# A change to a kernel

A Trainium2 kernel in raw Bass. Each change is traced through the code before it is run; then its result is given, and at the end why.

## The inputs

The reference program's inputs, by name, type and shape:

~~~text
L0_attn_x_bld: float32 [2, 1024, 128]
L0_attn_Wq: float32 [128, 16, 64]
L0_attn_Wkv_down: float32 [128, 32]
L0_attn_Wk_up: float32 [32, 16, 64]
L0_attn_Wv_up: float32 [32, 16, 64]
L0_attn_Wout: float32 [16, 64, 128]
L0_ffn_base_W: float32 [128, 128]
L0_ffn_base_b: float32 [128]
L0_ffn_shared_A: float32 [16, 128]
L0_ffn_shared_B: float32 [128, 16]
L0_ffn_routed_A: float32 [6, 16, 128]
L0_ffn_routed_B: float32 [6, 128, 16]
L0_ffn_router_W: float32 [6, 128]
L0_ffn_router_b: float32 [6]
L0_c: float32 [2, 128]
L0_wmod: float32 [128, 768]
L1_attn_in_proj_w: float32 [384, 128]
L1_attn_in_proj_b: float32 [384]
L1_attn_out_w: float32 [128, 128]
L1_attn_out_b: float32 [128]
L1_ffn_norm_w: float32 [128]
L1_ffn_w_macro: float32 [4, 128]
L1_ffn_w_micro: float32 [4, 2, 128]
L1_ffn_w1: float32 [8, 256, 128]
L1_ffn_w2: float32 [8, 128, 256]
L1_c: float32 [2, 128]
L1_wmod: float32 [128, 768]
~~~

## The kernel

This version passes the check below. Parts that the changes do not touch are left out, as marked.

~~~python
from contextlib import ExitStack
import numpy as np
import concourse.bass as bass
from concourse import mybir
F32 = mybir.dt.float32
F16 = mybir.dt.float16
BF16 = mybir.dt.bfloat16
ALU = mybir.AluOpType
ACT = mybir.ActivationFunctionType
AX = mybir.AxisListType
P = 128
B, L, D = 2, 1024, 128
T = B * L
NT = T // P
CH = 512
NC = T // CH
H0, C0, HD0 = 16, 32, 64
GR = 4
NG = B * H0 // GR
QB = L // P
# ... lines 21 to 37 left out
FILLS = [(j, i, h) for j in range(GR) for i in range(QB) for h in range(1 + (i >= 4))]
NF = len(FILLS)
SHARE = [4, 5, 4, 6, 6, 4, 4, 5, 5, 5, 0, 0]
assert sum(SHARE) == NF and len(SHARE) == SUB
TURN = SUB - 3
Q_LOTS = [(0, 1), (1, 2), (2, GR), (GR, NG)]
FFN_NORMS = [(n, c) for ns, h in (((3, 4), 0), ((3, 4), 1), ((5,), 0), ((5,), 1)) for n in ns
             for c in (2 * h, 2 * h + 1)]
UNITS = 2 * NC * E1
# ... lines 47 to 53 stand in the diff
def fills_of(k):
    return list(range(sum(SHARE[:k]), sum(SHARE[:k + 1])))
def later_q_of(k):
    return LATER_Q[2 * k:2 * k + 2]
def program(nc, a, out):
    with ExitStack() as ctx:
        def sb(name, shape, dt=F32):
            return ctx.enter_context(nc.sbuf_tensor(name, shape, dt))
        def sem(name):
            return ctx.enter_context(nc.semaphore(name))
        bank = [ctx.enter_context(nc.psum_tensor(f"bank{i}", [P, CH], F32)) for i in range(2)]
        stT = ctx.enter_context(nc.psum_tensor("stT", [P, 2, 2 * CH], F32))
        bankY = ctx.enter_context(nc.psum_tensor("bankY", [P, CH], F32))
        bankM = ctx.enter_context(nc.psum_tensor("bankM", [P, CH], F32))
        quad = [stT[:, i // 2, (i % 2) * CH:(i % 2 + 1) * CH] for i in range(4)]
        identf = sb("identf", [P, P])
# ... lines 70 to 77 left out
        rstd = sb("rstd", [P, T])
        hT = sb("hT", [P, T])
        cT = sb("cT", [P, 2, B])
# ... lines 81 to 85 left out
        NR = R0 * (E0 + 1)
        bwT = sb("bwT", [P, D])
        downT = sb("downT", [P, NR])
        up = sb("up", [NR, D])
        rw = sb("rw", [P, E0])
        rb = sb("rb", [P, E0])
        bb = sb("bb", [P, 1])
        earlier = sb("earlier", [P, E0, E0])
# ... lines 94 to 100 left out
        ga2 = sb("ga2", [P, B])
# ... lines 102 to 105 left out
        spread = sb("spread", [104, E1, P], F16)
        attn = ExitStack()
        def sa(name, shape, dt=F32):
            return attn.enter_context(nc.sbuf_tensor(name, shape, dt))
        wqT = sa("wqT", [HD0, H0, D])
        wkT = sa("wkT", [HD0, H0, C0])
        wvT = sa("wvT", [HD0, H0, C0])
# ... lines 113 to 124 stand in the diff
        probs = sa("probs", [P, 2, 2, 2 * CH])
        part_max = sa("part_max", [P, 2, GR, QB])
        row_max = sa("row_max", [P, GR * QB])
        neg_max = sa("neg_max", [GR * QB, P], F16)
        y_raw = x_rows[:, 0:NT // 2, :].rearrange("p (c n) d -> p c (n d)", c=2)
        ln_sum = x_rows[:, NT // 2:NT, :].rearrange("p (c n) d -> p c (n d)", c=2)
        y_part = hT[:, L:L + 2 * CH].rearrange("p (v t) -> p v t", v=2)
        q_stage = [probs[:, r, 0, 0:CH] for r in range(2)]
        inv_sum = sa("inv_sum", [P, 2, CH])
        y_n = sa("y_n", [P, 2, CH])
# ... lines 135 to 142 left out
        wx = sb("wx", [P, NT, NR])
        wxT = sb("wxT", [NR, T])
        lowr = sb("lowr", [NR, 2, CH])
        ffn = sb("ffn", [P, 2, CH])
# ... lines 147 to 156 left out
        w2 = sb("w2", [P, E1 * F1])
        w1h = sb("w1h", [P, 2, E1 * F1], F16)
        w2h = sb("w2h", [P, 2, E1 * F1], F16)
# ... lines 160 to 164 left out
        S = {n: sem(n) for n in (
            "c_loaded", "w_attn_loaded", "ident_step", "consts", "csil_step", "silu_ready", "mod_product", "mod_ready",
            "gate_step", "x_turned", "xT_ready", "qk_product", "qk_ready", "vo_product", "vo_ready", "lat_product",
            "lat_hi", "lat_ready", "latO_product", "latO_ready", "q_product", "q_hi_ready", "q_lo_ready", "q_staged", "q_lo_later",
            "scores_ready", "max_taken", "row_max_ready", "max_turned", "neg_max_ready", "max_placed",
            "st_ready", "exp_done", "masked", "pv_done", "y_done", "ln_done", "y_copied", "y_moved", "inv_ready", "y_n_ready",
            "vo_now_ready", "pool_passed", "proj_done", "x_updated", "out_turned", "out_rows", "stored")}
        x_loaded = [sem(f"x_loaded{c}") for c in range(NC)]
        q_placed = [sem(f"q_placed{i}") for i in range(len(Q_LOTS))]
        N = {n: sem("n_" + n) for n in ("mean", "centred", "squared", "var", "ln", "rstd", "scaled", "h")}
        W = {n: sem("w_" + n) for n in (
            "small_loaded", "w12_loaded", "consts_b", "logits", "logit_ready", "exp_in", "exp_out", "weights_ready",
            "wx_turned", "wxT_ready", "low_product", "low_ready", "ffn_product", "ffn_ready", "x_ffn",
# ... lines 178 to 182 left out
        E = {n: sem("e_" + n) for n in (
            "xn_scaled", "xn", "xn_hi", "xn_lo", "logits", "exp_in", "exp_out", "weights_ready", "cw_turned", "c_hi", "c_lo", "pre", "act",
# ... lines 185 to 189 left out
        def steps(eng, body):
# ... lines 191 to 195 left out
            body(5, 1, 1, 0)
            with eng.Fori(6, 8) as s:
                body(s, 1, 1, 1)
            body(8, None, 1, 1)
            body(9, None, None, 1)
        def norm_count(k, name, v):
            if k >= 3 and name in ("squared", "var", "ln", "rstd"):
                return NC * 3 + FFN_NORMS.index((k, v - 1)) + 1
            return NC * k + (2 if name == "h" and k == 3 else 0) + v
        LAST = NG
        def next_half(u):
            g = u // HALF + 1
            return (g // 2, g % 2, u % HALF) if 0 <= u and g < 4 else (0, 0, -1)
        def need(eng, s, v):
            if not isinstance(v, int) or v > 0:
# ... lines 211 to 221 left out
        def shifted_pieces(c):
            b, at = c // 2, (c % 2) * CH
            if at == 0:
# ... lines 225 to 233 stand in the diff
            return quad[2 + c % 2] if k < 5 else (bankM, bank[1])[c % 2][:]
        h2_count = sum(len(shifted_pieces(c)) for c in range(NC))
        kT = sq
        oT = rstd
        z = hT
        @block.sync
        def _(sp):
            for c in range(NC):
# ... lines 242 to 254 left out
            for dst, name in ((bwT, "bwT"), (downT, "downT"), (up, "up"), (rw, "rw"), (bb, "bb"), (wqkv, "wqkv"),
# ... lines 256 to 272 left out
            sp.wait_ge(S["x_updated"], 2 * NG)
            sp.dma_start(w1[:], a["w1"]).then_inc(W["w12_loaded"], 16)
            sp.dma_start(w2[:], a["w2"]).then_inc(W["w12_loaded"], 16)
# ... lines 276 to 278 left out
            sp.wait_ge(S["stored"], 16 * NC)
        @block.gpsimd
        def _(pool):
            pool.memset(identf[:], 0.0).then_inc(S["ident_step"], 1)
# ... lines 283 to 325 left out
            def body(s, bm, be, bp):
# ... lines 327 to 329 left out
                if isinstance(s, int) and s == LAST:
                    pool.wait_ge(S["vo_ready"], 1)
                    pool.memset(wx[:, :, 0:R0], 1.0).then_inc(W["consts_b"], 1)
                def normalise(c, g):
# ... lines 334 to 337 left out
                    pool.tensor_tensor(y_n[:, c, :], y_raw[:, c, :], inv_sum[:, c, :], ALU.mult)\
                        .then_inc(S["y_n_ready"], 1)
                for k in range(SUB):
                    if isinstance(s, int) and s == 0:
# ... lines 342 to 361 left out
                        normalise(0, s - 1)
                if bp is not None:
                    pool.wait_ge(S["proj_done"], 2 * (s - 1))
            steps(pool, body)
            pool.wait_ge(S["x_updated"], 2 * NG)
            pool.memset(cT16[0:96, :], 0.0).then_inc(W["consts_b"], 1)
            pool.wait_ge(N["h"], norm_count(2, "h", h2_count))
            pool.wait_ge(W["k_biased"], NC)
            def window(j, stage):
                if stage(2):
                    i, q = stage(2)
                    need(pool, W["v_product"], i - 1)
                    pool.sem_inc(S["pool_passed"], 1)
                    pool.tensor_copy(hwin[:, q, :], hT[:, bass.ds(i * P, P)]).then_inc(W["hwin_ready"], 1)
                if stage(0):
# ... lines 377 to 380 left out
                    for w in range(2):
                        pool.tensor_tensor(kx[:, q, w],
                                           kT[:, bass.ds(i * P + w * WIN, WIN)].unsqueeze(1).broadcast_to(shape),
                                           head_of[:].unsqueeze(2).broadcast_to(shape), ALU.mult)\
                            .then_inc(W["k_ready"], 1)
            windows(pool, window)
            for u in range(UNITS):
# ... lines 388 to 390 left out
                pool.tensor_tensor(h2, h2, cw[:, u % AHEAD, :].unsqueeze(1).broadcast_to([P, 2, CH]), ALU.mult)\
                    .then_inc(E["hid_w"], 1)
        @block.tensor
        def _(pe):
            mm = pe.matmul
            pe.wait_ge(S["ident_step"], 5)
            for c in range(NC):
                pe.wait_ge(x_loaded[c], 16)
                for i in range(4):
                    m = pe.transpose(quad[c][:, i * P:(i + 1) * P], x_rows[:, 4 * c + i, :], identf[:])
# ... lines 401 to 403 left out
            for l in range(2):
                for j in range(6):
                    m = mm(bankM[:, (6 * l + j) * B:(6 * l + j + 1) * B], wmod[:, l, j * D:(j + 1) * D],
                           csil[:, 2, l * B:l * B + B], start=True, stop=True)
            m.then_inc(S["mod_product"], 1)
            def mean(k, c):
                if k == 0:
                    pe.wait_ge(S["xT_ready"], c + 1)
                elif k == 1:
                    pe.wait_ge(S["x_updated"], NG if c < 2 else 2 * NG)
                    if c == 0:
# ... lines 415 to 421 stand in the diff
                    pe.wait_ge(N["centred"], norm_count(k, "centred", c - 1))
                mm(mean_bank(k, c), mean_w[:], xT[:, c * CH:(c + 1) * CH], start=True, stop=True)\
                    .then_inc(N["mean"], 1)
            def var(k, c):
                pe.wait_ge(N["squared"], norm_count(k, "squared", c + 1))
                if k in (0, 3, 4) and (k or c >= 2):
                    pe.wait_ge(N["ln"], norm_count(k, "ln", c + 1) - 2)
                if k == 5 and c % 2 == 0:
                    pe.wait_ge(E["c_lo"], NC + c)
                if k == 5 and c % 2:
                    pe.wait_ge(E["z"], c + 1)
                mm(var_bank(k, c), mean_w[:], sq[:, c * CH:(c + 1) * CH], start=True, stop=True)\
                    .then_inc(N["var"], 1)
            for c in range(NC):
                mean(0, c)
                if c:
                    var(0, c - 1)
            var(0, NC - 1)
            pe.wait_ge(S["w_attn_loaded"], 16 * 7)
            for h in range(H0):
                m = mm(bank[0][:, h * C0:(h + 1) * C0], wqT[:, h, :], wkT[:, h, :], start=True, stop=True)
            m.then_inc(S["qk_product"], 1)
            for g in range(H0 // GR):
                for j in range(GR):
                    h = GR * g + j
                    m = mm(bank[1][C0 * j:C0 * j + C0, g * D:(g + 1) * D], wvT[:, h, :], wo[:, h, :],
# ... lines 448 to 451 left out
            def latents(c):
                pe.wait_ge(N["h"], norm_count(0, "h", c + 1))
                if c >= 2:
                    pe.wait_ge(S["lat_ready"], c - 1)
                mm(bank[c % 2][0:96, :], wkv[:].rearrange("p r c -> p (r c)"), hT[:, c * CH:(c + 1) * CH],
                   start=True, stop=True).then_inc(S["lat_product"], 1)
            def queries(g, c):
# ... lines 459 to 464 left out
                mm(quad[n % 4], qk[:, (g % GR) * P:(g % GR + 1) * P],
                   hT[:, b * L + c * CH:b * L + (c + 1) * CH], start=True, stop=True).then_inc(S["q_product"], 1)
            latents(0)
            latents(1)
            pe.wait_ge(N["ln"], norm_count(0, "ln", NC))
# ... lines 470 to 473 left out
            for i in range(NT):
                m = mm(bankY[:, i * C0:(i + 1) * C0], hT[:, i * P:(i + 1) * P], wkv[:, 0, :], start=True, stop=True)
            m.then_inc(S["latO_product"], 1)
            def logits0(h):
# ... lines 478 to 490 stand in the diff
                def fill(f):
                    j, i, half = FILLS[f]
                    n = NF * s + f
                    if first and f < 2:
                        if f == 0:
                            pe.wait_ge(S["lat_ready"], NC)
# ... lines 497 to 501 left out
                    o = bank[f % 2]
                    m = mm(o[:, 0:width], q_st[0:96, bass.ds(GR * s + j, 1), i * P:(i + 1) * P]
                           .rearrange("p o t -> p (o t)"),
                           lat[0:96, bm * L + half * CH:bm * L + half * CH + width], start=True, stop=not diag)
                    if diag:
                        m = mm(o[:, width - P:width], identb[:], maskb[:], start=False, stop=True)
                    m.then_inc(S["scores_ready"], 1)
                def turn_max():
# ... lines 510 to 512 left out
                    pe.transpose(bankM[0:GR * QB, 0:P], row_max[:], identf[:]).then_inc(S["max_turned"], 1)
# ... lines 514 to 527 left out
                def values(k, g, bg, part):
# ... lines 529 to 531 left out
                    if part == 0:
# ... lines 533 to 536 left out
                        if segs[0][0] == 0 and not (isinstance(g, int) and g == 0 and k == 0):
# ... lines 538 to 540 left out
                    for x in range(2):
                        m = mm(bankY[64 * x:64 * x + 64, q0:CH], latO[:, bg * QB + kb, :],
# ... lines 543 to 545 left out
                def project(c):
                    pe.wait_ge(S["y_n_ready"], 2 * (s - 2) + c + 1)
                    if c == 0:
                        pe.wait_ge(S["vo_now_ready"], s - 1)
                        if be is not None:
                            pe.wait_ge(S["neg_max_ready"], s if bm is not None else NG)
                    else:
                        pe.wait_ge(S["x_updated"], 2 * (s - 2) + 1)
                    mm(bankM[:, :], vo_now[:], y_n[:, c, :], start=True, stop=True).then_inc(S["proj_done"], 1)
                if bm is not None:
                    lots = {0: [0], 1: [1], 4: [3]}.get(s, []) if isinstance(s, int) else [2] if bm == 0 else []
                    for i in lots:
                        pe.wait_ge(q_placed[i], 16 * 3 * GR)
                if be is not None and isinstance(s, int) and s == 1:
                    pe.wait_ge(S["q_staged"], 2 * NG - 2)
                    pe.wait_ge(S["latO_ready"], 1)
                for k in range(SUB if bm is not None or be is not None else 5):
# ... lines 563 to 570 stand in the diff
                    if before and before[2] is None:
                        before = None
                    work = []
# ... lines 574 to 577 left out
                    if before:
                        work += [lambda: values(*before, 0), lambda: values(*before, 1)]
# ... lines 580 to 588 left out
                        w()
                    for f in fl[done:]:
                        fill(f)
# ... lines 592 to 634 stand in the diff
            ffn_out(3)
            mean(2, 2)
            mean(2, 3)
            var(2, 2)
            var(2, 3)
            pe.wait_ge(W["pchain"], 14)
            mm(bank[0][:, 2 * P:2 * P + 1], owT[:], bqkv[:, 2:3], start=True, stop=True)\
                .then_inc(W["bias_product"], 1)
            for c in range(NC):
                pe.wait_ge(N["h"], norm_count(2, "h", (3, 3, h2_count, h2_count)[c]))
                need(pe, W["k_biased"], c - 1)
                mm((bankY, bankM)[c % 2][:], wqkv[:, D:2 * D], hT[:, c * CH:(c + 1) * CH], start=True, stop=True)\
                    .then_inc(W["k_product"], 1)
            def out_product(c):
                pe.wait_ge(W["o_ready"], 4 * (c + 1))
                if c >= 2:
                    pe.wait_ge(W["att_ready"], c - 1)
                mm(bank[c % 2][:], owT[:], oT[:, c * CH:(c + 1) * CH], start=True, stop=True)\
                    .then_inc(W["att_product"], 1)
            def window(j, stage):
                if stage(1):
# ... lines 656 to 659 left out
                    for w in range(2):
                        m = mm(quad[q][WIN * w:WIN * w + WIN, :], qw[:, q, WIN * w:WIN * w + WIN],
                               kx[:, q, w].rearrange("p h k -> p (h k)"), start=True, stop=True)
                    m.then_inc(W["s_product"], 1)
                if stage(0):
                    i, q = stage(0)
                    need(pe, W["q_ready"], i)
                    mm(bank[0][:, 0:P], wqkv[:, 0:D], hT[:, bass.ds(i * P, P)], start=True, stop=True)\
                        .then_inc(W["q_product"], 1)
                if stage(3):
# ... lines 670 to 672 left out
                    for r in range(NH // 2):
                        m = pe.transpose(quad[2 + q][:, r * P:(r + 1) * P],
# ... lines 675 to 706 left out
            def logits(k, h):
                pe.wait_ge(E["xn"], NC * k + 2 * h + 2)
# ... lines 709 to 713 left out
            def turn_weights(k, c):
                pe.wait_ge(E["weights_ready"], 2 * k + c // 2 + 1)
                if c % 2:
                    pe.wait_ge(E["c_lo"], NC * k + c)
# ... lines 718 to 727 left out
            def first_product(u):
# ... lines 729 to 741 left out
                mm(bankY[:], spread[:, e, :], cT16[:, cs], start=True, stop=True).then_inc(E["cb"], 1)
            def second_product(u):
                q, e = u // E1, u % E1
                pe.wait_ge(E["hid_lo"], u + 1)
                if e == 0:
                    need(pe, E["z"], q - 1)
                    if q in (3, 5):
                        pe.wait_ge(N["ln"], norm_count(5, "ln", q - 1))
# ... lines 750 to 770 left out
            pe.wait_ge(N["ln"], norm_count(4, "ln", NC))
# ... lines 772 to 789 left out
        def _(act):
            A = nc.scalar.activation
            act.preload_act_table_set("natural_log_exp_and_others")
            act.wait_ge(S["c_loaded"], 64)
            A(csil[:, 0, :], cT[:].rearrange("p l b -> p (l b)"), ACT.Exp, scale=-1.0).then_inc(S["csil_step"], 1)
            for c in range(NC):
                act.wait_ge(S["x_turned"], c + 1)
                A(xT[:, c * CH:(c + 1) * CH], quad[c], ACT.Copy).then_inc(S["xT_ready"], 1)
            def square(k, c):
                if k <= 3:
                    act.wait_ge(N["centred"], norm_count(k, "centred", c + 1))
                elif k == 4:
                    act.wait_ge(N["h"], norm_count(3, "h", c + 1))
                else:
                    act.wait_ge(E["z"], c + 1)
                cs = slice(c * CH, (c + 1) * CH)
                A(sq[:, cs], (xc if k <= 3 else z)[:, cs], ACT.Square).then_inc(N["squared"], 1)
            def inv_root(k, c):
                cs, eps = slice(c * CH, (c + 1) * CH), int(k > 3)
                act.wait_ge(N["var"], norm_count(k, "var", c + 1))
                A(rstd[:, cs], var_bank(k, c), ACT.Ln, bias=epsc[:, eps:eps + 1]).then_inc(N["ln"], 1)
                act.wait_ge(N["ln"], norm_count(k, "ln", c + 1))
                A(rstd[:, cs], rstd[:, cs], ACT.Exp, scale=-0.5).then_inc(N["rstd"], 1)
            for c in range(NC):
                square(0, c)
                if c:
                    inv_root(0, c - 1)
            inv_root(0, NC - 1)
            act.wait_ge(S["qk_product"], 1)
            A(qk[:], bank[0][:], ACT.Copy, scale=HD0 ** -0.5).then_inc(S["qk_ready"], 1)
            def latents(c):
                act.wait_ge(S["lat_product"], c + 1)
                A(lat[0:96, c * CH:(c + 1) * CH], bank[c % 2][0:96, :], ACT.Copy).then_inc(S["lat_hi"], 1)
            def queries(g, c):
                n = 2 * g + c
                act.wait_ge(S["q_product"], n + 1)
                A(q_hi[g // GR][:, g % GR, c * CH:(c + 1) * CH], quad[n % 4], ACT.Copy).then_inc(S["q_hi_ready"], 1)
                if n >= 2:
                    need(act, S["q_lo_later"], n - 3)
                    A(q_stage[n % 2], quad[n % 4], ACT.Copy).then_inc(S["q_staged"], 1)
# ... lines 830 to 833 left out
            latents(2)
            latents(3)
            def exp_logits0(h):
# ... lines 837 to 842 stand in the diff
                    act.wait_ge(S["q_lo_later"], 2 * NG - 2)
                def exps(k):
                    n = SUB * (s - 1) + k
                    c, segs = TILES[k % NTL]
                    width = segs[1][2] + CH - segs[1][1]
                    for x in range(2):
                        act.wait_ge(S["st_ready"], 2 * n + x + 1)
                        if x == 0 and not (isinstance(s, int) and s == 1 and k < 2):
                            act.wait_ge(S["pv_done"], n - 1)
                        A(probs[:, k % 2, x, 0:width], stT[:, x, 0:width], ACT.Exp).then_inc(S["exp_done"], 1)
                def logs(pair, c, g):
                    act.wait_ge(S["y_copied"], 4 * g + 2 * pair + c + 1)
                    if pair == 0 and not (isinstance(g, int) and g == 0):
                        act.wait_ge(S["y_n_ready"], 2 * (g - 1) + c + 1)
                    for x in range(2):
                        j = 2 * pair + x
                        A(y_raw[C0 * j:C0 * j + C0, c, :], y_part[64 * x:64 * x + C0, c, :], ACT.Copy)\
                            .then_inc(S["y_moved"], 1)
                        A(ln_sum[C0 * j:C0 * j + C0, c, :], y_part[64 * x + C0:64 * x + 2 * C0, c, :], ACT.Ln)\
                            .then_inc(S["ln_done"], 1)
                    if pair == 1:
                        act.wait_ge(S["ln_done"], 8 * g + (6 if c == 0 else 8))
                        if not (isinstance(g, int) and g == 0):
                            act.wait_ge(S["y_n_ready"], 2 * (g - 1) + c + 1)
                        A(inv_sum[:, c, :], ln_sum[:, c, :], ACT.Exp, scale=-1.0).then_inc(S["inv_ready"], 1)
# ... lines 868 to 878 stand in the diff
                        if k == 2:
                            logs(0, 0, s - 1)
                        if k == NTL:
                            logs(0, 1, s - 1)
                        if k == NTL + 2:
                            logs(1, 0, s - 1)
# ... lines 885 to 922 stand in the diff
            ffn_out(3)
            square(2, 2)
# ... lines 925 to 930 stand in the diff
                A(kT[:, c * CH:(c + 1) * CH], (bankY, bankM)[c % 2][:], ACT.Identity, bias=bqkv[:, 1:2])\
                    .then_inc(W["k_biased"], 1)
            def window(j, stage):
                if stage(2):
# ... lines 935 to 937 left out
                    A(pw[:, q], sub[:, q], ACT.Exp).then_inc(W["exp_ready"], 1)
                if stage(0):
# ... lines 940 to 942 left out
                    A(qw[:, q, :], bank[0][:, 0:P], ACT.Identity, bias=bq_s[:], scale=HD1 ** -0.5)\
                        .then_inc(W["q_ready"], 1)
                if stage(3):
# ... lines 946 to 948 left out
                    A(pT[:, q], quad[2 + q][:], ACT.Copy).then_inc(W["pT_ready"], 1)
                    act.wait_ge(W["v_product"], i + 1)
                    A(vw[:, q].rearrange("p w c -> p (w c)"), bank[1][:, 0:2 * P], ACT.Copy)\
# ... lines 952 to 954 left out
            for c in range(NC):
# ... lines 956 to 958 left out
                A(ffn[:, c % 2, :], bank[c % 2][:], ACT.Identity, bias=ob_v[:]).then_inc(W["att_ready"], 1)
            def xn_high(k, c):
                act.wait_ge(E["xn"], NC * k + c + 1)
                if k:
                    act.wait_ge(E["pre"], E1 * (c + 1))
                A(xnh[:, 0, c * CH:(c + 1) * CH], xc[:, c * CH:(c + 1) * CH], ACT.Copy).then_inc(E["xn_hi"], 1)
            def exp_logits(k, h):
                act.wait_ge(E["exp_in"], 2 * k + h + 1)
                A(pr[:, 0:NT // 2], lg[:, 0:NT // 2], ACT.Exp).then_inc(E["exp_out"], 1)
            def weights_high(k, c):
                act.wait_ge(E["cw_turned"], NC * k + c + 1)
                A(cT16[0:E1, c * CH:(c + 1) * CH], bankM[0:E1, :], ACT.Copy).then_inc(E["c_hi"], 1)
# ... lines 971 to 996 left out
            for u in range(UNITS):
# ... lines 998 to 1016 left out
                A(cw[:, u % AHEAD, :], bankY[:], ACT.Copy).then_inc(E["cw"], 1)
                act.wait_ge(E["pre"], u + 1)
                need(act, E["hid_lo"], u - AHEAD + 1)
                A(hid[:, u % AHEAD, :], stT[:, u % 2, :], ACT.Silu, scale=1.0 / UP).then_inc(E["act"], 1)
            rows_out(NC - 1)
        def add_ffn(dve, V, c):
            dve.wait_ge(W["ffn_ready"], c + 1)
            cs = slice(c * CH, (c + 1) * CH)
            V.scalar_tensor_tensor(out=xT[:, cs], in0=ffn[:, c % 2, :], scalar=mod[:, 0, 5, c // 2:c // 2 + 1],
                                   in1=xT[:, cs], op0=ALU.mult, op1=ALU.add).then_inc(W["x_ffn"], 1)
# ... lines 1027 to 1032 left out
        def _(dve):
# ... lines 1034 to 1045 left out
            def centre(k, c):
                cs = slice(c * CH, (c + 1) * CH)
                dve.wait_ge(N["mean"], norm_count(k, "mean", c + 1))
                V.tensor_tensor(xc[:, cs], xT[:, cs], mean_bank(k, c), ALU.subtract).then_inc(N["centred"], 1)
# ... lines 1050 to 1062 left out
            def modulate(k, c):
                l, sh, sc = ((0, 0, 1), (0, 3, 4), (1, 0, 1), (1, 3, 4))[k]
                cs, b = slice(c * CH, (c + 1) * CH), c // 2
                dve.wait_ge(N["rstd"], norm_count(k, "rstd", c + 1))
                V.scalar_tensor_tensor(out=xc[:, cs], in0=xc[:, cs], scalar=mod[:, l, sc, b:b + 1],
                                       in1=rstd[:, cs], op0=ALU.mult, op1=ALU.mult).then_inc(N["scaled"], 1)
                dve.wait_ge(N["scaled"], norm_count(k, "scaled", c + 1))
                for to, at, m in shifted_pieces(c) if k == 2 else [(c * CH, c * CH, CH)]:
                    V.tensor_scalar(hT[:, to:to + m], xc[:, at:at + m], mod[:, l, sh, b:b + 1], None, ALU.add)\
                        .then_inc(N["h"], 1)
# ... lines 1073 to 1075 left out
            V.tensor_copy(vo[:].rearrange("p g d -> p (g d)"), bank[1][:]).then_inc(S["vo_ready"], 1)
# ... lines 1077 to 1094 left out
            V.tensor_copy(latO[:, :, 0:C0], bankY[:].rearrange("p (n c) -> p n c", c=C0)).then_inc(S["latO_ready"], 1)
# ... lines 1096 to 1102 left out
            def route0(h, step):
                ts, n = slice(h * NT // 2, (h + 1) * NT // 2), NT // 2
                l, p, w = lg[:, ts, 0:E0], pr[:, ts, 0:E0], wts[:, ts, 0:E0]
                m, total, r = st[:, 0, ts, 0:1], st[:, 4, ts, 0:1], rank[:, ts, 0:E0]
                g = gt[:, ts].rearrange("p t (e f) -> p t e f", e=E0)
                q = eq[:, ts].rearrange("p t (e f) -> p t e f", e=E0)
                wide = [P, n, E0, E0]
                if step == 0:
                    dve.wait_ge(W["logits"], h + 1)
                    both(V.tensor_tensor(l, (bank[0][:], quad[2])[h][:, 0:n * E0].rearrange("p (t e) -> p t e", e=E0),
                                         rb[:].unsqueeze(1).broadcast_to([P, n, E0]), ALU.add))
                    both(V.tensor_reduce(m, l.unsqueeze(2), AX.X, ALU.max))
                    V.tensor_tensor(l, l, m.broadcast_to([P, n, E0]), ALU.subtract).then_inc(W["exp_in"], 1)
                if step == 1:
                    dve.wait_ge(W["exp_out"], h + 1)
                    both(V.tensor_reduce(m, p.unsqueeze(2), AX.X, ALU.add))
                    both(V.reciprocal(m, m))
                    both(V.tensor_tensor(p, p, m.broadcast_to([P, n, E0]), ALU.mult))
                if step == 2:
                    dve.wait_ge(W["pchain"], 14)
                    other, own = p.unsqueeze(2).broadcast_to(wide), p.unsqueeze(3).broadcast_to(wide)
                    both(V.tensor_tensor(g, other, own, ALU.is_gt), V.tensor_tensor(q, other, own, ALU.is_equal))
                    both(V.tensor_tensor(q, q, earlier[:].unsqueeze(1).broadcast_to(wide), ALU.mult))
                    both(V.tensor_tensor(g, g, q, ALU.add))
                if step == 3:
                    both(V.tensor_reduce(r, g, AX.X, ALU.add))
                    both(V.tensor_scalar(r, r, 1.5, None, ALU.is_lt))
                    both(V.tensor_tensor(w, p, r, ALU.mult))
                    both(V.tensor_reduce(total, w.unsqueeze(2), AX.X, ALU.add))
                if step == 4:
                    both(V.tensor_scalar(total, total, 1e-6, None, ALU.add))
                    both(V.reciprocal(total, total))
                    both(V.tensor_tensor(w, w, total.broadcast_to([P, n, E0]), ALU.mult))
# ... lines 1136 to 1141 stand in the diff
                    width = min(CH, (i + 1) * P - half * CH)
                    dve.wait_ge(S["scores_ready"], NF * s + f + 1)
                    V.tensor_reduce(part_max[:, half, j, i:i + 1], bank[f % 2][:, 0:width], AX.X, ALU.max)\
                        .then_inc(S["max_taken"], 1)
                def copy_y(pair, c, g):
                    v = 4 * g + 2 * pair + c
                    dve.wait_ge(S["pv_done"], SUB * g + NTL * pair + (2 if c == 0 else NTL))
                    if not (isinstance(g, int) and v < 2):
                        dve.wait_ge(S["ln_done"], 2 * (v - 1))
                        dve.wait_ge(S["y_moved"], 2 * (v - 1))
                    V.tensor_copy(y_part[:, c, :], bankY[:, :]).then_inc(S["y_copied"], 1)
                def update(c):
                    dve.wait_ge(S["proj_done"], 2 * (s - 2) + c + 1)
                    cs = slice(bp * L + c * CH, bp * L + (c + 1) * CH)
# ... lines 1156 to 1167 stand in the diff
                    if k == 0 and bp is not None:
                        copy_y(1, 1, s - 2)
                    if be is not None:
# ... lines 1171 to 1180 left out
                    if bm is not None and k == TURN:
                        dve.wait_ge(S["max_taken"], NF * (s + 1))
                        if not (isinstance(s, int) and s == 0):
                            dve.wait_ge(S["max_turned"], s)
                        V.tensor_tensor(row_max[:].rearrange("p (j i) -> p j i", j=GR), part_max[:, 0],
                                        part_max[:, 1], ALU.max).then_inc(S["row_max_ready"], 1)
# ... lines 1187 to 1220 stand in the diff
            V.tensor_scalar(bq_s[:], bqkv[:, 0:1], HD1 ** -0.5, None, ALU.mult).then_inc(W["dchain"], 1)
            chain2[0] += 1
            V.tensor_scalar(ga2[:], mod[:, 1, 2, :], 2.0, None, ALU.mult).then_inc(W["prep"], 1)
            add_ffn(dve, V, 2)
# ... lines 1225 to 1233 stand in the diff
                if stage(5):
                    i, q = stage(5)
                    dve.wait_ge(W["o_product"], i + 1)
                    o = (bankY, bankM)[q]
                    V.reciprocal(inv_w[:, q, :], o[:, P:2 * P]).then_inc(W["inv_ready"], 1)
                    dve.wait_ge(W["inv_ready"], i + 1)
                    V.tensor_tensor(oT[:, bass.ds(i * P, P)], o[:, 0:P], inv_w[:, q, :], ALU.mult)\
                        .then_inc(W["o_ready"], 1)
                if stage(1):
                    i, q = stage(1)
                    s4 = quad[q].rearrange("p (h k) -> p h k", h=NH)
# ... lines 1245 to 1251 left out
            def add_attention(c):
                dve.wait_ge(W["att_ready"], c + 1)
                b = c // 2
                for to, at, m in shifted_pieces_back(c):
                    V.scalar_tensor_tensor(out=xT[:, to:to + m], in0=ffn[:, c % 2, at:at + m],
                                           scalar=ga2[:, b:b + 1], in1=xT[:, to:to + m], op0=ALU.mult,
                                           op1=ALU.add).then_inc(W["x_att"], 1)
            def rms(k, c):
                cs = slice(c * CH, (c + 1) * CH)
                dve.wait_ge(N["rstd"], norm_count(4 + k, "rstd", c + 1))
                V.scalar_tensor_tensor(out=xc[:, cs], in0=z[:, cs], scalar=nw[:], in1=rstd[:, cs],
                                       op0=ALU.mult, op1=ALU.mult).then_inc(E["xn"], 1)
            def xn_low(k, c):
                cs = slice(c * CH, (c + 1) * CH)
                dve.wait_ge(E["xn_hi"], NC * k + c + 1)
                V.tensor_tensor(xnh[:, 1, cs], xc[:, cs], xnh[:, 0, cs], ALU.subtract).then_inc(E["xn_lo"], 1)
            def weights_low(k, c):
                cs = slice(c * CH, (c + 1) * CH)
                dve.wait_ge(E["c_hi"], NC * k + c + 1)
# ... lines 1271 to 1284 left out
            def route(k, h, step):
# ... lines 1286 to 1314 left out
                if step == 4:
# ... lines 1316 to 1319 left out
                    V.tensor_tensor(w4[:, :, :, 1], best, w4[:, :, :, 0], ALU.subtract)\
                        .then_inc(E["weights_ready"], 1)
            def add_mixed(q):
                cs = slice(q % NC * CH, (q % NC + 1) * CH)
                dve.wait_ge(E["y"], E1 * (q + 1))
                V.scalar_tensor_tensor(out=z[:, cs], in0=bank[q % 2][:], scalar=1.0 / UP, in1=z[:, cs],
                                       op0=ALU.mult, op1=ALU.add).then_inc(E["z"], 1)
            def final(c):
                cs = slice(c * CH, (c + 1) * CH)
                dve.wait_ge(E["z"], NC + c + 1)
                V.scalar_tensor_tensor(out=xT[:, cs], in0=z[:, cs], scalar=mod[:, 1, 5, c // 2:c // 2 + 1],
                                       in1=xT[:, cs], op0=ALU.mult, op1=ALU.add).then_inc(x_final, 1)
# ... lines 1332 to 1412 left out
~~~

## The check

Each version is built for the chip and then run in the instruction-level simulator with its race detector on. The run must end, and the outputs must be finite and agree with the reference within bounds. A version can fail by a data race, a semaphore race, a deadlock, NaN or inf, wrong values, a read of memory that it has not written, or a refusal by the build. The simulator fills memory that was never written with NaN and refuses most reads of bytes that still belong to an earlier tile. The race detector takes semaphore waits and drains, with what follows from them, as order. Queue order serves between TensorE's matmuls and transposes, except in the row-tile case below; on another engine it does not order a compute instruction's write after an earlier compute instruction's read, whatever the distance. It also counts as data races, when nothing orders them, two engines on one PSUM bank and 32-partition quadrant, reads included; two matmuls from different row tiles of one tiling mode into one bank and quadrant; and two Pool instructions in which different Q7 cores both read or both write the same 16 partitions, the cores being counted from each operand's start partition. A wait on an engine's compute instruction covers its earlier compute instructions. Most reads of SBUF or PSUM bytes last written under another tensor's name are refused, padding included.

## Change 1, to the kernel above

~~~diff
--- before.py
+++ after.py
@@ -47,7 +47,7 @@
 HALF = 2 * E1
 AHEAD = 3
 OUT_AT = [UNITS - 14, UNITS - 12, UNITS - 6]
-ROUTE0_AT = [5, 7, 8, 9, 10]
+ROUTE0_AT = [4, 5, 5, 6, 6]
 ROUTE_AT = [5, 6, 8, 9, 10]
 LAST_STAGE = 5
 LATER_Q = [(n // 2, n % 2) for n in range(2, 2 * NG)]
@@ -113,12 +113,12 @@
         wo = sa("wo", [HD0, H0, D])
         wkv = sa("wkv", [P, 3, C0])
         qk = sa("qk", [P, H0 * C0])
+        q_hi0 = sa("q_hi0", [P, NG // 2, L], F16)
+        q_lo0 = sa("q_lo0", [P, NG // 2, L], F16)
         vo = sa("vo", [P, H0 // GR, D])
         vo_now = sa("vo_now", [P, D])
         lat = sa("lat", [97, T], F16)
         latO = sa("latO", [P, NT, 2 * C0])
-        q_hi0 = sa("q_hi0", [P, NG // 2, L], F16)
-        q_lo0 = sa("q_lo0", [P, NG // 2, L], F16)
         q_hi = [q_hi0[:], xc[:].bitcast(F16).rearrange("p (g t) -> p g t", t=L)]
         q_lo = [q_lo0[:], sq[:].bitcast(F16).rearrange("p (g t) -> p g t", t=L)]
         q_st = sa("q_st", [97, B * H0, L], F16)
@@ -225,9 +225,15 @@
                 return [((b + 1) * L - SHIFT, b * L, SHIFT), (b * L, b * L + SHIFT, CH - SHIFT)]
             return [(b * L + at - SHIFT, b * L + at, CH)]
         def mean_bank(k, c):
-            return bank[c][:] if k == 1 and c < 2 else quad[c % 2]
+            return bank[c][:] if k in (1, 2) and c < 2 else quad[c % 2]
+        def wx_bank(c):
+            return bank[1 - c][:] if c < 2 else quad[c % 2]
+        def low_bank(c):
+            return (bank[1], bank[0], bank[1], bankY)[c][:]
+        def out_bank(c):
+            return (bank[1], bank[0], bankM, bank[0])[c][:]
         def var_bank(k, c):
-            if k == 1 and c < 2:
+            if k in (1, 2) and c < 2:
                 return bank[c][:]
             if k in (1, 2):
                 return quad[c % 2]
@@ -415,7 +421,8 @@
                         pe.wait_ge(S["max_taken"], NF * NG)
                 elif k == 2:
                     pe.wait_ge(W["x_ffn"], c + 1)
-                    pe.wait_ge(N["ln"], norm_count(1, "ln", c + 3) if c < 2 else norm_count(2, "ln", c - 1))
+                    if c >= 2:
+                        pe.wait_ge(W["wxT_ready"], c + 1)
                 else:
                     pe.wait_ge(W["x_att"], (3, 3, 6, 6)[c])
                 if k in (0, 3) and c >= 2:
@@ -478,13 +485,29 @@
                 pe.wait_ge(N["h"], norm_count(1, "h", 2 * h + 2))
                 if h == 0:
                     pe.wait_ge(W["small_loaded"], 16 * 12)
-                else:
-                    pe.wait_ge(W["wxT_ready"], 1)
                 for i in range(NT // 2):
                     at = h * L + i * P
                     m = mm((bank[0][:], quad[2])[h][:, i * E0:(i + 1) * E0], hT[:, at:at + P], rw[:],
                            start=True, stop=True)
                 m.then_inc(W["logits"], 1)
+            def low(c):
+                pe.wait_ge(N["h"], norm_count(1, "h", c + 1))
+                if c < 2:
+                    pe.wait_ge(W["wxT_ready"], c + 1)
+                mm(low_bank(c)[0:NR, :], downT[:], hT[:, c * CH:(c + 1) * CH], start=True, stop=True)\
+                    .then_inc(W["low_product"], 1)
+            def turn_wx(c):
+                pe.wait_ge(W["weights_ready"], c // 2 + 1)
+                for i in range(4):
+                    m = pe.transpose(wx_bank(c)[0:NR, i * P:(i + 1) * P], wx[:, 4 * c + i, :], identf[:])
+                m.then_inc(W["wx_turned"], 1)
+            def ffn_out(c):
+                o = out_bank(c)
+                if c < 2:
+                    pe.wait_ge(W["low_ready"], c + 1)
+                mm(o, bwT[:], hT[:, c * CH:(c + 1) * CH], start=True, stop=False)
+                pe.wait_ge(W["low_ready"], c + 1)
+                mm(o, up[:], lowr[:, c % 2, :], start=False, stop=True).then_inc(W["ffn_product"], 1)
             def body(s, bm, be, bp):
                 first = isinstance(s, int) and s == 0
                 last = isinstance(s, int) and s == LAST
@@ -563,8 +586,14 @@
                     if last and k in (0, 2):
                         for c in range(2):
                             (mean, var)[k // 2](1, c)
-                    if last and k == 5:
+                    if last and k == 4:
                         logits0(0)
+                    if last and k in (7, 8, 10):
+                        for c in range(2):
+                            (turn_wx, low, None, ffn_out)[k - 7](c)
+                    if isinstance(s, int) and s > LAST and k in (0, 2):
+                        for c in range(2):
+                            (mean, var)[k // 2](2, c)
                     before = (k - 1, s - 1, be) if k else (SUB - 1, s - 2, bp)
                     if k and be is None:
                         before = None
@@ -592,43 +621,13 @@
                     if bp is not None and k in (2, 4):
                         project(k // 2 - 1)
             steps(pe, body)
-            def low(c):
-                pe.wait_ge(N["h"], norm_count(1, "h", c + 1))
-                if c >= 2:
-                    pe.wait_ge(W["low_ready"], c - 1)
-                mm((bank[1], bankY)[c % 2][0:NR, :], downT[:], hT[:, c * CH:(c + 1) * CH], start=True, stop=True)\
-                    .then_inc(W["low_product"], 1)
-            def turn_wx(c):
-                pe.wait_ge(W["weights_ready"], c // 2 + 1)
-                if c >= 2:
-                    pe.wait_ge(W["wxT_ready"], c - 1)
-                for i in range(4):
-                    m = pe.transpose(quad[2 + c % 2][0:NR, i * P:(i + 1) * P], wx[:, 4 * c + i, :], identf[:])
-                m.then_inc(W["wx_turned"], 1)
-            def ffn_out(c):
-                if c >= 2:
-                    pe.wait_ge(W["ffn_ready"], c - 1)
-                o = (bankM, bank[0])[c % 2]
-                mm(o[:], bwT[:], hT[:, c * CH:(c + 1) * CH], start=True, stop=False)
-                pe.wait_ge(W["low_ready"], c + 1)
-                mm(o[:], up[:], lowr[:, c % 2, :], start=False, stop=True).then_inc(W["ffn_product"], 1)
             mean(1, 2)
             mean(1, 3)
-            low(0)
-            low(1)
-            turn_wx(0)
-            turn_wx(1)
             var(1, 2)
             var(1, 3)
-            ffn_out(0)
-            ffn_out(1)
             logits0(1)
             low(2)
             low(3)
-            mean(2, 0)
-            mean(2, 1)
-            var(2, 0)
-            var(2, 1)
             turn_wx(2)
             turn_wx(3)
             ffn_out(2)
@@ -837,6 +836,14 @@
                 act.wait_ge(W["exp_in"], h + 1)
                 ts = slice(h * NT // 2, (h + 1) * NT // 2)
                 A(pr[:, ts, 0:E0], lg[:, ts, 0:E0], ACT.Exp).then_inc(W["exp_out"], 1)
+            def turned_wx(c):
+                act.wait_ge(W["wx_turned"], c + 1)
+                A(wxT[:, c * CH:(c + 1) * CH], wx_bank(c)[0:NR, :], ACT.Copy).then_inc(W["wxT_ready"], 1)
+            def ffn_out(c):
+                act.wait_ge(W["ffn_product"], c + 1)
+                if c >= 2:
+                    act.wait_ge(W["x_ffn"], c - 1)
+                A(ffn[:, c % 2, :], out_bank(c), ACT.Identity, bias=bb[:]).then_inc(W["ffn_ready"], 1)
             def body(s, bm, be, bp):
                 last = isinstance(s, int) and s == LAST
                 if be is not None and isinstance(s, int) and s == 1:
@@ -868,11 +875,14 @@
                 for k in range(SUB):
                     if be is not None:
                         exps(k)
-                    if last and k in (1, 3):
+                    if last and k in (1, 2):
                         for c in range(2):
-                            (square, inv_root)[k // 3](1, c)
-                    if last and k == 6:
+                            (square, inv_root)[k - 1](1, c)
+                    if last and k == 4:
                         exp_logits0(0)
+                    if last and k in (7, 10):
+                        for c in range(2):
+                            (turned_wx, ffn_out)[k // 10](c)
                     if k == 0 and bp is not None:
                         logs(1, 1, s - 2)
                     if be is not None:
@@ -885,38 +895,24 @@
                     if isinstance(s, int) and s == 0:
                         for q in later_q_of(k):
                             queries(*q)
+                    if isinstance(s, int) and s > LAST and k in (1, 3):
+                        for c in range(2):
+                            (square, inv_root)[k // 3](2, c)
                     if bm is not None and k == TURN:
                         act.wait_ge(S["max_turned"], s + 1)
                         if not (isinstance(s, int) and s == 0):
                             act.wait_ge(S["max_placed"], 16 * s)
                         A(neg_max[:], bankM[0:GR * QB, 0:P], ACT.Copy, scale=-1.0).then_inc(S["neg_max_ready"], 1)
             steps(act, body)
-            def turned_wx(c):
-                act.wait_ge(W["wx_turned"], c + 1)
-                A(wxT[:, c * CH:(c + 1) * CH], quad[2 + c % 2][0:NR, :], ACT.Copy).then_inc(W["wxT_ready"], 1)
-            def ffn_out(c):
-                act.wait_ge(W["ffn_product"], c + 1)
-                if c >= 2:
-                    act.wait_ge(W["x_ffn"], c - 1)
-                A(ffn[:, c % 2, :], (bankM, bank[0])[c % 2][:], ACT.Identity, bias=bb[:]).then_inc(W["ffn_ready"], 1)
             def high_weights(dst, src):
                 A(dst[:, 0, :], src[:], ACT.Copy, scale=UP).then_inc(W["w_hi"], 1)
             square(1, 2)
             square(1, 3)
-            turned_wx(0)
-            turned_wx(1)
             inv_root(1, 2)
             inv_root(1, 3)
-            ffn_out(0)
-            ffn_out(1)
+            exp_logits0(1)
             act.wait_ge(W["w12_loaded"], 32)
             high_weights(w1h, w1)
-            exp_logits0(1)
-            square(2, 0)
-            square(2, 1)
-            inv_root(2, 0)
-            inv_root(2, 1)
-            high_weights(w2h, w2)
             turned_wx(2)
             turned_wx(3)
             ffn_out(2)
@@ -925,6 +921,7 @@
             square(2, 3)
             inv_root(2, 2)
             inv_root(2, 3)
+            high_weights(w2h, w2)
             act.wait_ge(W["prep"], 1)
             for c in range(NC):
                 act.wait_ge(W["k_product"], c + 1)
@@ -1136,6 +1133,13 @@
                     dve.wait_ge(W["consts_b"], 1)
                     V.tensor_copy(wx[:, ts, R0:NR].rearrange("p t (e r) -> p t e r", r=R0),
                                   w.unsqueeze(3).broadcast_to([P, n, E0, R0])).then_inc(W["weights_ready"], 1)
+            def weigh(c):
+                dve.wait_ge(W["low_product"], c + 1)
+                dve.wait_ge(W["wxT_ready"], c + 1)
+                if c >= 2:
+                    dve.wait_ge(W["ffn_product"], c - 1)
+                V.tensor_tensor(lowr[:, c % 2, :], low_bank(c)[0:NR, :], wxT[:, c * CH:(c + 1) * CH],
+                                ALU.mult).then_inc(W["low_ready"], 1)
             def body(s, bm, be, bp):
                 def take(f):
                     j, i, half = FILLS[f]
@@ -1156,12 +1160,22 @@
                     V.scalar_tensor_tensor(out=xT[:, cs], in0=bankM[:, :], scalar=mod[:, 0, 2, bp:bp + 1],
                                            in1=xT[:, cs], op0=ALU.mult, op1=ALU.add).then_inc(S["x_updated"], 1)
                 for k in range(SUB):
+                    if isinstance(s, int) and s > LAST and k in (1, 6):
+                        for c in range(2):
+                            (centre, modulate)[k // 6](2, c)
                     if isinstance(s, int) and s == LAST:
-                        if k in (1, 4):
+                        if k in (1, 3):
                             for c in range(2):
-                                (centre, modulate)[k // 4](1, c)
-                        if k in ROUTE0_AT:
-                            route0(0, ROUTE0_AT.index(k))
+                                (centre, modulate)[k // 3](1, c)
+                        for step in range(5):
+                            if ROUTE0_AT[step] == k:
+                                route0(0, step)
+                        if k == 9:
+                            weigh(0)
+                            weigh(1)
+                        if k == 11:
+                            add_ffn(dve, V, 0)
+                            add_ffn(dve, V, 1)
                     fl = fills_of(k) if bm is not None else []
                     for f in fl[:-1]:
                         take(f)
@@ -1187,34 +1201,16 @@
                 if bp is not None:
                     dve.wait_ge(S["x_updated"], 2 * (s - 1))
             steps(dve, body)
-            def weigh(c):
-                dve.wait_ge(W["low_product"], c + 1)
-                dve.wait_ge(W["wxT_ready"], c + 1)
-                if c >= 2:
-                    dve.wait_ge(W["ffn_product"], c - 1)
-                V.tensor_tensor(lowr[:, c % 2, :], (bank[1], bankY)[c % 2][0:NR, :], wxT[:, c * CH:(c + 1) * CH],
-                                ALU.mult).then_inc(W["low_ready"], 1)
             def low_weights(n, dst, src):
                 dve.wait_ge(W["w_hi"], n)
                 V.scalar_tensor_tensor(out=dst[:, 1, :], in0=src[:], scalar=UP, in1=dst[:, 0, :],
                                        op0=ALU.mult, op1=ALU.subtract).then_inc(W["w_lo"], 1)
             centre(1, 2)
             centre(1, 3)
-            weigh(0)
-            weigh(1)
             modulate(1, 2)
             modulate(1, 3)
-            add_ffn(dve, V, 0)
-            add_ffn(dve, V, 1)
-            route0(1, 0)
-            centre(2, 0)
-            centre(2, 1)
-            route0(1, 1)
-            route0(1, 2)
-            modulate(2, 0)
-            route0(1, 3)
-            modulate(2, 1)
-            route0(1, 4)
+            for step in range(5):
+                route0(1, step)
             low_weights(1, w1h, w1)
             weigh(2)
             weigh(3)
@@ -1225,9 +1221,9 @@
             add_ffn(dve, V, 3)
             centre(2, 2)
             centre(2, 3)
-            low_weights(2, w2h, w2)
             modulate(2, 2)
             modulate(2, 3)
+            low_weights(2, w2h, w2)
             dve.wait_ge(W["bias_product"], 1)
             V.tensor_tensor(ob_v[:], bank[0][:, 2 * P:2 * P + 1], ob[:], ALU.add).then_inc(W["prep"], 1)
             def window(j, stage):
~~~

### Trace

1. Hunks in diff order.
 - ROUTE0_AT becomes [4, 5, 5, 6, 6].
 - `q_hi0` and `q_lo0` move ahead of `vo` in the attention space, with unchanged sizes.
 - `mean_bank` and `var_bank` give bank[c] for k in (1, 2), c < 2. `wx_bank`, `low_bank` and `out_bank` are new.
 - PE `mean` for k == 2 drops the wait on N["ln"] and adds `wxT_ready` for c >= 2.
 - PE `logits0(1)` drops its `wxT_ready` wait. `low`, `turn_wx` and `ffn_out` get new banks and waits.
 - PE body: logits0(0) at k=4, turn_wx/low/ffn_out at k=7, 8, 10 of step 8. mean(2, 0..1) and var(2, 0..1) enter step 9 at k=0 and 2. The tail loses them.
 - ACT: step 8 gets square/inv_root at k=1, 2, exp_logits0 at 4, turned_wx at 7 and ffn_out at 10. Step 9 gets square(2) and inv_root(2) at k=1, 3. The second `high_weights` moves later.
 - DVE: step 8 gets centre(1)/modulate(1) at k=1, 3, the route steps, weigh at 9 and add_ffn at 11. Step 9 gets centre(2) and modulate(2) at k=1, 6. The tail is reordered.

2. Space. Can wx, wxT, lowr and ffn, now written in step 8, land on live attention data? wqT through qk take 8192+2048+2048+8192+384+2048 = 22912 bytes. The moved pair adds 16384, so `vo` starts at 39296 from the attention base. wxT, lowr and ffn are 8192+4096+4096 = 16384 and wx is 64·NR, at most 8192. If they start at that base, they end by 24576, below `vo`. Lines 135 to 142 are left out, so the base itself cannot be confirmed. Nothing printed contradicts it.

3. Step 8 banks. bm is None there, so fills leave bank[0] and bank[1] free. logits0(0) in bank[0] waits for h of norm 1, which follows the ACT read of the variance. turn_wx(0) and turn_wx(1) use bank[1] and bank[0] after `weights_ready` >= 1, which follows route0's read of bank[0]. low(0) and low(1) return to bank[1] and bank[0] after `wxT_ready` 1 and 2, which are the ACT reads of those banks. ffn_out(0) and ffn_out(1) wait for `low_ready` 1 and 2, the DVE reads. These reuses are closed.

4. Step 8 progress. Does a stage wait on a later k? DVE modulate at k=3 needs rstd from ACT k=2, which needs var from PE k=2. route0 step 0 at k=4 needs logits from PE k=4, and step 1 at k=5 needs ACT k=4. weights_ready at DVE k=6 feeds PE k=7, then ACT k=7, PE k=8, DVE k=9, PE k=10, ACT k=10 and DVE k=11. Each arrow points to an equal or later k. The copy_y calls on lines 1171 to 1180 are left out, so their place is taken from the waits alone. Nothing shown makes a cycle in this step.

5. hT and xT. modulate(2, 0..1) overwrites hT of batch 0 on DVE after add_ffn waited `ffn_ready`, which follows the ffn products that read hT. route0 waited for the logits that read it too. add_ffn changes batch 0 of xT while step 8 updates bp = 1, so the columns are disjoint.

6. Bank handover into step 9. mean(2, 0) writes bank[0] after `pe.wait_ge(W["x_ffn"], c + 1)`, that is 1. Does x_ffn 1 cover every read of bank[0]? out_bank(0) is bank[1] and out_bank(1) is bank[0]. x_ffn 1 follows `ffn_ready` 1, the ACT read of bank[1] only. The ACT read of bank[0] raises ffn_ready to 2. PE's values at k=11 concern exps(10), which precede ffn_out on ACT. Waits in lines 514 to 545 are left out. The printed lines do not order mean(2, 0) after that read, so a bank conflict is possible here. mean(2, 1) in bank[1] with x_ffn 2 is covered.

7. Counts of the norm semaphores. `norm_count` for k < 3 returns `NC * k + ... + v`, and the diff does not touch it. It assumes that all four chunks of norm 1 precede those of norm 2. Increments of N["mean"] in PE order: four for k=0, then mean(1, 0) and mean(1, 1) in step 8 make 6. In step 9 mean(2, 0) and mean(2, 1) make 7 and 8. mean(1, 2) and mean(1, 3) come only after `steps(pe, body)`.

8. DVE in step 9, k=1: centre(2, 0) executes `dve.wait_ge(N["mean"], norm_count(k, "mean", c + 1))`. The value is 4·2 + 0 + 1 = 9. N["mean"] stands at 8. Can PE supply the ninth? It comes from mean(1, 2), behind the rest of step 9 on PE.

9. PE in step 9, k=2: var(2, 0) executes `pe.wait_ge(N["squared"], norm_count(k, "squared", c + 1))`, also 9. N["squared"] has 4 from norm 0 and 2 from square(1, 0..1), so 6. PE therefore stops before mean(1, 2).

10. ACT in step 9, k=1: square(2, 0) waits for N["centred"] >= 9. That count is 4 + 2 = 6, and the next increments belong to centre(2, 0), where DVE is blocked. ACT's own square(1, 2) stands after `steps(act, body)`. Is there another incrementer of these semaphores? The printed increments of mean, squared and centred lie in those three helpers only, and the queues are in program order. The cycle is DVE on mean 9, PE on squared 9, ACT on centred 9. Even if DVE passed, chunks (1, 2) and (1, 3) also need x_updated 2·NG, whose last updates belong to DVE's step 9.

11. The remaining places, briefly. The tail low_bank(2) = bank[1] and low_bank(3) = bankY, and mean(2, 2..3) in quad with `wxT_ready` 3 and 4, come after the stop and cannot matter before it.

12. Weighing. The bank[0] handover in step 6 rests partly on unseen waits and is a possible conflict, which could be reported just before the stop. The count mismatch of steps 7 to 10 is certain on every schedule: the values asked for assume an order that the moved calls no longer follow, and three engines block in step 9. The forecast is a deadlock there.

Verdict before the run: it deadlocks (chance of passing: 3 in 100).

### Result

The version failed with a data race.

~~~text
PsumBankConflict: PSUM bank conflict (core 0): PE WRITE(bank0) and the earlier Activation READ(bank0) both use PSUM bank 0, partitions 0-31, and nothing orders them: the earlier instruction is Activation instruction #400 and engine PE is only synchronized with Activation instructions through #399.
Prior Instruction I-6736 : ACT Activation wait:S[w_ffn_product]>=2 out=[dt.float32@ffn_set+512:[[1024, 128], [1, 512]]] in=[dt.float32@bank0_set:[[512, 128], [1, 512]], dt.float32@bb_set:[[1, 128], [1, 1]], 1, 0] func=ActivationFunctionType.Identity  update:S[w_ffn_ready]++1
Current Instruction I-4200 :  PE Matmult wait:S[w_x_ffn]>=1 out=[dt.float32@bank0_set:[[512, 128], [1, 512]]] in=[dt.float32@xT_set:[[2048, 128], [1, 512]], dt.float32@mean_w_set:[[128, 128], [1, 128]]] start_tensor_calc=True stop_tensor_calc=True tile_size=(128, 128) tile_position=(0, 0)  update:S[n_mean]++1
~~~

## Trying a fix

Step 6 found it: I-4200 is mean(2, 0) with `w_x_ffn` >= 1, covering Activation #399; I-6736, #400, still reads bank0 for chunk 1. PE needs x_ffn 2. The miscount of steps 7 to 10 holds too, so `norm_count` must follow the moved order.

~~~diff
--- before.py
+++ after.py
@@ -200,4 +200,8 @@
             body(9, None, None, 1)
         def norm_count(k, name, v):
+            if k == 1 and v > 2:
+                v += 3 if name == "h" else 2
+            if k == 2 and v <= (3 if name == "h" else 2):
+                v -= 2
             if k >= 3 and name in ("squared", "var", "ln", "rstd"):
                 return NC * 3 + FFN_NORMS.index((k, v - 1)) + 1
@@ -421,5 +425,5 @@
                         pe.wait_ge(S["max_taken"], NF * NG)
                 elif k == 2:
-                    pe.wait_ge(W["x_ffn"], c + 1)
+                    pe.wait_ge(W["x_ffn"], max(c + 1, 2))
                     if c >= 2:
                         pe.wait_ge(W["wxT_ready"], c + 1)
~~~

x_ffn 2 follows ffn_ready 2, so both bank reads end before either mean. Step 9 now asks for counts 7 and 8, the tail's norm 1 for 9 and 10; for h, batch 0 of norm 2 ends at 9, norm 1 at 11, norm 2 at 14. Later counts stay. The risk is a conflict over a bank or attention space in left-out lines, behind the old stop; the printed chains look closed. Chance of passing: 77 in 100.

The patched version passed the check.

The pass confirms that the patched version has neither the bank conflict nor a hang; it was not run on a chip. The wait for x_ffn 2 cures the race: `mean(2, 0)` can no longer start once the first `add_ffn` alone is done. The moved work stays in steps 8 and 9. No run tested the `norm_count` hunk alone, so its need rests on the count in steps 7 to 10.

## Why change 1 failed

A write to a PSUM bank needs an order after another engine's earlier read of that same bank and 32-partition quadrant. The check states it, and the Trainium skill's PSUM page gives it for the chip: a TensorE write at the same time as a ScalarE read of one bank and quadrant raises an error, and the read can return wrong data. On a chip this version could meet that collision (not run). Before the change, `mean(2, 0)` used quad[0], a bank apart from those of `ffn_out`.

The trace in hindsight. Step 12 is false in its forecast. Step 6 had named the exact pair; step 12 called it "a possible conflict" and ranked it below a stop "certain on every schedule". It granted that the conflict could be reported "just before the stop" and yet forecast the stop, although the order within step 9 decides it: PE issues `mean(2, 0)` at k=0 on x_ffn 1, while the stop begins at DVE's k=1 wait and PE's k=2 `var`. The conflicting write therefore comes before the hang. The missing order is no matter of timing either: the printed wait that would cover the read, x_ffn 2 in `mean(2, 1)`, comes after `mean(2, 0)`.

Steps 7 to 10 recount correctly: mean, squared and centred are asked for 9 and have 8, 6 and 6. That hang is likely real but was not run alone, since the race ended the first run. The patched version does not have it: its `norm_count` counts batch 0 of norm 2 ahead of batch 1 of norm 1, in the order issued.

To carry over. When a product is moved to banks that earlier results leave in a different order, check for each new write that its waits, or what follows from them, cover every earlier access by another engine to that same bank and quadrant. When a missing order and a deadlock are both found, rank the race first if each of its two accesses stands ahead of the blocking wait in its own engine's queue.
